# A change to a kernel

A Trainium2 kernel in raw Bass. Each change is traced through the code before it is run; then its result is given, and at the end why.

## The inputs

The reference program's inputs, by name, type and shape:

~~~text
x: float32 [32, 64, 256]
ctx_512: float32 [32, 1601, 64]
L0_xattn_Wq: float32 [256, 256]
L0_xattn_Wkv_expand: float32 [512, 64]
L0_xattn_Wout: float32 [256, 256]
L0_attn_Wq: float32 [256, 2048]
L0_attn_Wk: float32 [256, 512]
L0_attn_Wv: float32 [256, 512]
L0_attn_Wo: float32 [2048, 256]
L0_ffn_norm_w: float32 [256]
L0_ffn_w_gv: float32 [2048, 256]
L0_ffn_w_out: float32 [256, 1024]
~~~

## The kernel

This version passes the check below. Parts that the changes do not touch are left out, as marked.

~~~python
from contextlib import ExitStack
import numpy as np
import concourse.bass as bass
from concourse import mybir
F32 = mybir.dt.float32
F32R = mybir.dt.float32r
BF16 = mybir.dt.bfloat16
ALU = mybir.AluOpType
ACT = mybir.ActivationFunctionType
AX = mybir.AxisListType
ADD_ALL = bass.bass_isa.ReduceOp.add
P = 128
BATCH, SQ, D = 32, 64, 256
L = 64
ROWS = BATCH * SQ
TILES = ROWS // P
CT = 4
CHUNKS = TILES // CT
CR = CT * P
CB = CR // SQ
KD = D // P
XH, XD = 16, 16
OCT = 8
XV = XD + 1
AH, AG, AD = 16, 4, 128
PAIRS = AH // 2
GH = AH // AG
FH = 4 * D
FK = FH // P
EPS = 1e-5
QB = 127.0
ROUND = 1.5 * 2.0 ** 23
PIECE = 512
K_BANK = (0, 1, 3, 0)
V_BANK = (1, 3, 0, 1)
UN = 6
HN = 5
def build(nc, x, ctxT, x_wqT, x_wkT, x_wvT, x_woutT, a_wq, a_wk, a_wv, a_wo, f_norm, f_wgvT, f_woutT,
          c_ident, c_causal, c_cosq, c_cosk, out):
    es = ExitStack()
    with es:
        def sb(name, shape, dt=F32):
            return es.enter_context(nc.sbuf_tensor(name, shape, dt))
        def sem(name):
            return es.enter_context(nc.semaphore(name))
        xres = sb("xres", [P, TILES, D])
        ident = sb("ident", [P, P])
        ident_bf = sb("ident_bf", [P, P], BF16)
        causal = sb("causal", [P, SQ])
        cosq = sb("cosq", [P, SQ])
        cosk = sb("cosk", [P, SQ])
        power = sb("power", [P, 2 * CT])
        round_bias = sb("round_bias", [P, 1])
        bn = sb("bn", [P, CT, 6])
        mv_c = sb("mv_c", [P, CT, 2])
        carrier = sb("carrier", [P, 4 + CHUNKS])
        mv = sb("mv", [P, TILES, 2])
        veps = sb("veps", [P, 4, TILES])
        rstd = sb("rstd", [P, 4, TILES])
        hn = sb("hn", [P, CT, D])
        hT_hi = sb("hT_hi", [P, KD, CR], F32R)
        hT_lo = sb("hT_lo", [P, KD, CR], F32R)
        stage = sb("stage", [P, 2, PIECE])
# ... lines 64 to 69 left out
        wgv = sb("wgv", [P, KD, 2 * FH], BF16)
# ... lines 71 to 78 left out
        wscale = sb("wscale", [P, 2])
        winv = sb("winv", [P, 2])
        with ExitStack() as p1:
            def sb1(name, shape, dt=F32):
                return p1.enter_context(nc.sbuf_tensor(name, shape, dt))
# ... lines 84 to 95 left out
        with ExitStack() as p2:
            def sb2(name, shape, dt=F32):
                return p2.enter_context(nc.sbuf_tensor(name, shape, dt))
            kT = sb2("kT", [P, AG, CR])
            vpad = sb2("vpad", [P, 2, CT, AG * AD])
            oT_hi = sb2("oT_hi", [P, 2, GH, CR], F32R)
            oT_lo = sb2("oT_lo", [P, 2, GH, CR], F32R)
        with ExitStack() as p3:
            def sb3(name, shape, dt=F32):
                return p3.enter_context(nc.sbuf_tensor(name, shape, dt))
            norm_w = sb3("norm_w", [P, D])
            u_sb = sb3("u_sb", [P, 2, D])
            ur_sb = sb3("ur_sb", [P, 2, D])
            uq_sb = sb3("uq_sb", [P, 2, D], BF16)
            uT_sb = sb3("uT_sb", [P, 2, D], BF16)
            ln_sb = sb3("ln_sb", [P, 2, D])
            rowf = sb3("rowf", [P, 2, 8])
            silu = sb3("silu", [P, FH])
            hid = sb3("hid", [P, 2, FH])
            hidr = sb3("hidr", [P, 2, FH])
            hidq = sb3("hidq", [P, 2, FH], BF16)
            hidT = sb3("hidT", [P, 2, FH], BF16)
        psum = es.enter_context(nc.psum_tensor("psum", [P, 8, 512], F32))
        s_x = [sem(f"x_loaded{i}") for i in range(CHUNKS)]
# ... lines 120 to 123 left out
        s_pieceused = sem("piece_used")
        s_out = sem("output_stored")
        s_norm = sem("norm_weights_loaded")
# ... lines 127 to 139 left out
        s_rstd = sem("rstd_ready")
# ... lines 141 to 190 left out
        p2_ye = sem("p2_yT_in_sbuf")
        p2_yt = sem("p2_y_ready")
        p2_x = sem("p2_residual_updated")
        p3_u = sem("p3_row_steps")
        p3_t = sem("p3_rows_scaled")
        p3_q = sem("p3_rows_quantised")
        p3_qT = sem("p3_rows_transposed")
        p3_qe = sem("p3_rowsT_in_sbuf")
        p3_gv = sem("p3_gate_value_ready")
        p3_sg = sem("p3_silu_ready")
        p3_h = sem("p3_hidden_steps")
        p3_t2 = sem("p3_hidden_scaled")
        p3_q2 = sem("p3_hidden_quantised")
        p3_hT = sem("p3_hidden_transposed")
        p3_he = sem("p3_hiddenT_in_sbuf")
        p3_o = sem("p3_down_ready")
        p3_r = sem("p3_residual_steps")
        p3_y = sem("p3_output_ready")
# ... lines 209 to 212 left out
        s2_sb = sc_sb[:, 0, CR:2 * CR]
        yT_sb = sc_sb[:, 1, :].rearrange("p (c r) -> p c r", c=KD)
        pT2 = pT_sb[:, :, :].rearrange("p g (t n) -> p g t n", t=CT)
        def bank(i, n=1):
            return psum[:, i:i + n, :].rearrange("p b n -> p (b n)")
        def f32(ap):
            return ap.bitcast(F32)
        x_d = x.rearrange("(t p) c -> p t c", p=P)
        out_d = out.rearrange("(t p) c -> p t c", p=P)
        def k_on_p(w):
            return w.rearrange("(k p) n -> p k n", p=P)
        gv_flat = f_wgvT.rearrange("(p k) n -> p (k n)", p=P)
        fo_flat = f_woutT.rearrange("(p k) n -> p (k n)", p=P)
        wq_d, wk_d, wv_d, wo_d, gv_d, fo_d = (k_on_p(w) for w in (a_wq, a_wk, a_wv, a_wo, f_wgvT, f_woutT))
        def cols(dram, sbuf_list, k, n0):
            return dram[:, k, n0:n0 + PIECE], [t[:, k, n0:n0 + PIECE] for t in sbuf_list]
# ... lines 229 to 237 left out
        N_ATT, N_MLP = len(att_pieces), len(mlp_pieces)
        def transpose(dst, src, idn):
            return nc.tensor.matmul(dst, src, idn, start=True, stop=True, is_transpose=True)
        block = es.enter_context(nc.Block())
        @block.sync
        def _(sp):
            for c in range(CHUNKS):
                sp.dma_start(xres[:, c * CT:(c + 1) * CT, :],
                             x_d[:, c * CT:(c + 1) * CT, :]).then_inc(s_x[c], 16)
            def load_piece(i):
                if i >= 2:
                    sp.wait_ge(s_pieceused, i - 1)
                dst, src = stage[:, i % 2, :], (att_pieces + mlp_pieces)[i][0]
                if len(src.shape) == 3:
                    dst = dst.rearrange("p (k n) -> p k n", k=src.shape[1])
                sp.dma_start(dst, src).then_inc(s_piece[i % 2], 16)
            for c in range(CHUNKS):
                sp.wait_ge(p1_ke, c + 1)
                if c == 0:
                    sp.wait_ge(s_zero, 7)
                for h in range(OCT):
                    rows = slice(h * XD, (h + 1) * XD)
                    for m in range(KD):
                        sp.dma_start(kbd[rows, m, :, h, :],
                                     kraw[rows, m, :].rearrange("p (b k) -> p b k", b=CB)
                                     ).then_inc(p1_kbd, 16)
                for i in range(c * N_ATT // CHUNKS, (c + 1) * N_ATT // CHUNKS):
                    load_piece(i)
            for i in range(N_ATT, N_ATT + N_MLP):
                load_piece(i)
            sp.wait_ge(p2_x, TILES)
            sp.dma_start(norm_w[:, :], f_norm.to_broadcast([P, D])).then_inc(s_norm, 16)
            with sp.Fori(0, CHUNKS) as it:
                sp.wait_ge(p3_y, it * CT + CT)
                sp.dma_start(out_d[:, bass.ds(it * CT, CT), :],
                             xres[:, bass.ds(it * CT, CT), :]).then_inc(s_out, 16)
            sp.wait_ge(s_out, 16 * CHUNKS)
        @block.gpsimd
        def _(pool):
            pool.wait_ge(s_zero, 4)
            def inv_root(use, c, ready, n_uses=1):
                pool.wait_ge(s_mv, ready)
                sl = slice(c * CT, (c + 1) * CT)
                nc.gpsimd.tensor_tensor(rstd[:, use:use + n_uses, sl], veps[:, use:use + n_uses, sl],
                                        power[:, 0:n_uses * CT].rearrange("p (u t) -> p u t", u=n_uses),
                                        ALU.pow).then_inc(s_rstd, 1)
            def split(i):
                hi, lo = att_pieces[i][1]
                pool.wait_ge(s_piece[i % 2], 16 * (i // 2 + 1))
                nc.gpsimd.tensor_scalar(hi, stage[:, i % 2, :], 1.0, None, ALU.mult).then_inc(s_psplit, 1)
                pool.wait_ge(s_psplit, i + 1)
                nc.gpsimd.tensor_tensor(lo, stage[:, i % 2, :], f32(hi), ALU.subtract).then_inc(s_pieceused, 1)
            inv_root(0, 0, 1)
            for c in range(CHUNKS):
                for i in range(c * N_ATT // CHUNKS, (c + 1) * N_ATT // CHUNKS):
                    split(i)
                if c + 1 < CHUNKS:
                    inv_root(0, c + 1, 2 * c + 2)
                if c + 1 == CHUNKS:
                    pool.wait_ge(s_abs, 2 * CHUNKS)
                    nc.gpsimd.partition_all_reduce(wtot[:, :, :].rearrange("p w c -> p (w c)"),
                                                   wabs[:, :, :].rearrange("p w c -> p (w c)"),
                                                   P, ADD_ALL).then_inc(s_tot, 1)
                inv_root(1, c, min(2 * c + 3, 2 * CHUNKS))
            pool.wait_ge(s_scale, 1)
            for i, (src, (dst,), which) in enumerate(mlp_pieces):
                n, b = N_ATT + i, (N_ATT + i) % 2
                pool.wait_ge(s_piece[b], 16 * (n // 2 + 1))
                st = stage[:, b, :]
                nc.gpsimd.tensor_scalar(st, st, winv[:, which:which + 1], 1.0,
                                        ALU.mult, ALU.min).then_inc(s_pq, 1)
                pool.wait_ge(s_pq, 2 * i + 1)
                nc.gpsimd.tensor_scalar(st, st, -1.0, ROUND, ALU.max, ALU.add).then_inc(s_pq, 1)
                pool.wait_ge(s_pq, 2 * i + 2)
                nc.gpsimd.tensor_scalar(dst, st, -ROUND, None, ALU.add).then_inc(s_pieceused, 1)
            for c in range(CHUNKS):
                inv_root(2, c, 2 * CHUNKS + c + 1, n_uses=2)
            for t in range(TILES):
                i = t % 2
                pool.wait_ge(p3_u, UN * (t + 1))
                pool.wait_ge(s_rstd, 2 * CHUNKS + t // CT + 1)
                nc.gpsimd.tensor_scalar(ln_sb[:, i, :], xres[:, t, :], mv[:, t, 0:1], rstd[:, 2, t:t + 1],
                                        ALU.subtract, ALU.mult).then_inc(p3_r, 1)
                pool.wait_ge(p3_r, 2 * t + 1)
                nc.gpsimd.tensor_tensor(xres[:, t, :], xres[:, t, :], ln_sb[:, i, :],
                                        ALU.add).then_inc(p3_r, 1)
                pool.wait_ge(p3_t2, t + 1)
                if t >= 2:
                    pool.wait_ge(p3_hT, t - 1)
                nc.gpsimd.tensor_scalar(hidq[:, i, :], hidr[:, i, :], -ROUND, None,
                                        ALU.add).then_inc(p3_q2, 1)
        @block.scalar
        def _(act):
            for dst, src in ((ident, c_ident), (causal, c_causal), (cosq, c_cosq),
# ... lines 332 to 339 left out
            def load_ctx(c):
                act.dma_start(ctx_c[0:L, :], ctxT[:, bass.ds(c * CR, CR)]).then_inc(s_ctx, 16)
            def k_front(c):
                act.wait_ge(p1_k, c + 1)
                nc.scalar.copy(kraw[:, :, :], bank(0, 2)).then_inc(p1_ke, 1)
            def h_front(c):
                act.wait_ge(p1_hT, c + 1)
                nc.scalar.copy(hT_hi[:, :, :], bank(2, 2)).then_inc(p1_hi, 1)
            def q_front(c):
                act.wait_ge(p1_q, c + 1)
                nc.scalar.mul(qT_sb[:, :], bank(2, 2), XD ** -0.5).then_inc(p1_qe, 1)
            def phase_1(it, more):
                if more:
# ... lines 353 to 355 left out
                act.dma_start(kraw[:, :, :].rearrange("p k n -> p (k n)"),
                              gv_flat[:, bass.ds(it * 2 * PIECE, 2 * PIECE)]).then_inc(s_fpiece, 16)
                act.dma_start(fstage[:, :],
                              fo_flat[:, bass.ds(it * PIECE, PIECE)]).then_inc(s_fpiece, 16)
                def exp_scores(j):
                    act.wait_ge(p1_sh, it * CT + j + 1)
                    nc.scalar.activation(sc_sb[:, j % 2, :], sc_sb[:, j % 2, :],
                                         ACT.Exp).then_inc(p1_p, 1)
                def evacuate_probs(j):
                    act.wait_ge(p1_pT, it * CT + j + 1)
                    nc.scalar.copy(pT_sb[:, j % 2, :], bank(4, 2)).then_inc(p1_pe, 1)
                def evacuate_oT(j):
                    act.wait_ge(p1_oT, it * CT + j + 1)
                    nc.scalar.copy(xoT[:, :, :], psum[:, 7, D:2 * D]).then_inc(p1_oe, 1)
# ... lines 370 to 399 left out
            def h_front(c):
                act.wait_ge(p2_hT, c + 1)
                nc.scalar.copy(hT_hi[:, :, :], bank(0, 2)).then_inc(p2_hi, 1)
# ... lines 403 to 408 left out
            def phase_2(it, more):
                def softmax_and_probs(s):
                    act.wait_ge(p2_sh, it * PAIRS + s + 1)
                    nc.scalar.activation(s2_sb, s2_sb, ACT.Exp).then_inc(p2_e, 1)
                def evacuate_probs(s):
                    act.wait_ge(p2_pT, it * PAIRS + s + 1)
                    g, e = s // 2, s % 2
                    nc.scalar.copy(pT2[:, g % 2, :, e * P:(e + 1) * P],
                                   bank(2).rearrange("p (t n) -> p t n", t=CT)).then_inc(p2_pe, 1)
                def evacuate_o(g, t):
                    act.wait_ge(p2_o, (it * AG + g) * CT + t + 1)
                    nc.scalar.copy(oT_hi[:, g % 2, :, t * P:(t + 1) * P].rearrange("p h (b q) -> p h b q", b=2),
                                   bank(4 + t % 2).rearrange("p (b h q) -> p h b q", b=2, h=GH)
                                   ).then_inc(p2_oh, 1)
                def evacuate_scores(s):
                    act.wait_ge(p2_sT, it * PAIRS + s + 1)
                    nc.scalar.copy(sT_sb, bank(2)).then_inc(p2_se, 1)
                for s in range(PAIRS):
                    g = s // 2 - 1
                    if s >= 1:
                        softmax_and_probs(s - 1)
                    if s % 2 == 1 and g >= 0:
                        evacuate_o(g, 2)
                        evacuate_o(g, 3)
                    if s >= 1:
                        evacuate_probs(s - 1)
                    evacuate_scores(s)
                    if s % 2 == 0 and g >= 0:
                        evacuate_o(g, 0)
                        evacuate_o(g, 1)
                softmax_and_probs(PAIRS - 1)
                if more:
                    h_front(it + 1)
                evacuate_probs(PAIRS - 1)
                for t in range(CT):
                    evacuate_o(AG - 1, t)
                if more:
                    v_front(it + 1, 0)
                    v_front(it + 1, 1)
                act.wait_ge(p2_y, it + 1)
                nc.scalar.copy(yT_sb[:, :, :], bank(6, 2)).then_inc(p2_ye, 1)
                if more:
                    v_front(it + 1, 2)
                    v_front(it + 1, 3)
            act.wait_ge(p1_x, TILES)
            h_front(0)
            for j in range(CT):
# ... lines 456 to 458 left out
            phase_2(CHUNKS - 1, False)
            nc.scalar.preload_act_table(ACT.Silu)
            act.wait_ge(p2_x, TILES)
            with act.Fori(0, CHUNKS) as it:
                def scale_rows(j):
                    act.wait_ge(p3_u, (it * CT + j + 1) * UN)
                    nc.scalar.activation(ur_sb[:, j % 2, :], u_sb[:, j % 2, :], ACT.Identity,
                                         bias=round_bias[:, 0:1], scale=rowf[:, j % 2, 1:2]).then_inc(p3_t, 1)
                def evacuate_rowsT(j):
                    act.wait_ge(p3_qT, it * CT + j + 1)
                    nc.scalar.copy(uT_sb[:, j % 2, :], psum[:, 0, 0:P].bitcast(BF16)).then_inc(p3_qe, 1)
                def evacuate_hiddenT(j):
                    act.wait_ge(p3_hT, it * CT + j + 1)
                    nc.scalar.copy(hidT[:, j % 2, :], psum[:, 1, :].bitcast(BF16)).then_inc(p3_he, 1)
                for j in range(CT + 1):
                    if j == 0:
                        scale_rows(0)
                        evacuate_rowsT(0)
                    if j < CT:
                        act.wait_ge(p3_gv, it * CT + j + 1)
                        nc.scalar.activation(silu[:, :], bank(4, 2), ACT.Silu,
                                             scale=rowf[:, j % 2, 2:3]).then_inc(p3_sg, 1)
                    if j >= 1:
                        evacuate_hiddenT(j - 1)
                    if j + 1 < CT:
                        scale_rows(j + 1)
                        evacuate_rowsT(j + 1)
                    if j < CT:
                        act.wait_ge(p3_h, (it * CT + j + 1) * HN)
                        nc.scalar.activation(hidr[:, j % 2, :], hid[:, j % 2, :], ACT.Identity,
                                             bias=round_bias[:, 0:1], scale=rowf[:, j % 2, 5:6]
                                             ).then_inc(p3_t2, 1)
        @block.vector
        def _(dve):
            nc.vector.memset(xwk[:, :], 0.0).then_inc(s_zero, 1)
            nc.vector.memset(xwv[:, :], 0.0).then_inc(s_zero, 1)
            nc.vector.memset(ctx_c[:, :], 0.0).then_inc(s_zero, 1)
            nc.vector.memset(power[:, :], -0.5).then_inc(s_zero, 1)
            nc.vector.memset(round_bias[:, :], ROUND)
            nc.vector.memset(vbd[:, :, :, :, :], 0.0).then_inc(s_zero, 1)
            dve.wait_ge(s_zero, 5)
            nc.vector.memset(vbd[0:SQ, :, :, 0, XD:XV], 1.0)
            nc.vector.memset(vbd[SQ:P, :, :, 1, XD:XV], 1.0).then_inc(s_zero, 1)
            nc.vector.memset(kbd[:, :, :, :, :], 0.0).then_inc(s_zero, 1)
            dve.wait_ge(s_const, 16 * 4)
            nc.vector.tensor_copy(ident_bf[:, :], ident[:, :]).then_inc(s_set_dve, 1)
            dve.wait_ge(s_w1, 16 * 4)
            nc.vector.tensor_copy(xwq_hi[:, :, :], xwq_raw).then_inc(s_set_dve, 1)
            dve.wait_ge(s_set_dve, 2)
            nc.vector.tensor_tensor(xwq_lo[:, :, :], xwq_raw, f32(xwq_hi[:, :, :]),
                                    ALU.subtract).then_inc(s_set_dve, 1)
            def chunk_stats(use, first, n):
                for j in range(CT):
                    nc.vector.bn_stats(bn[:, j, :], xres[:, first + j, :]).then_inc(s_stat, 1)
                dve.wait_ge(s_stat, n * 2 * CT + CT)
                nc.vector.memset(carrier[:, 0:1], 0.0)
# ... lines 515 to 522 left out
                nc.vector.tensor_scalar(mv[:, bass.ds(first, CT), :], mv_c[:, :, :],
                                        1.0, None, ALU.mult).then_inc(s_mv, 1)
            def normalise(use, it, done):
                for j in range(CT):
                    nc.vector.tensor_scalar(hn[:, j, :], xres[:, it * CT + j, :],
                                            mv[:, it * CT + j, 0:1], rstd[:, use, bass.ds(it * CT + j, 1)],
                                            ALU.subtract, ALU.mult).then_inc(done, 1)
            def per_head(ap, n):
                return ap.unsqueeze(2).to_broadcast([P, ap.shape[1], n])
            def low_half(hi_ready, lo_ready, banks, c):
                dve.wait_ge(hi_ready, c + 1)
                nc.vector.tensor_tensor(hT_lo[:, :, :].rearrange("p k r -> p (k r)"), bank(banks, 2),
                                        f32(hT_hi[:, :, :]).rearrange("p k r -> p (k r)"),
                                        ALU.subtract).then_inc(lo_ready, 1)
            def v_front(c):
                dve.wait_ge(p1_v, c + 1)
# ... lines 539 to 566 left out
                def update_residual(j):
                    n = it * CT + j
                    dve.wait_ge(p1_y, n + 1)
                    nc.vector.tensor_tensor(xres[:, n, :], xres[:, n, :], psum[:, 7, 0:D],
                                            ALU.add).then_inc(p1_x, 1)
# ... lines 572 to 618 left out
            def per_batch(cos):
                return cos[:, :].unsqueeze(1).to_broadcast([P, CB, SQ])
            def k_front(c, g):
                dve.wait_ge(p2_k, c * AG + g + 1)
                nc.vector.tensor_tensor(kT[:, g, :].rearrange("p (b k) -> p b k", b=CB),
                                        bank(K_BANK[g]).rearrange("p (b k) -> p b k", b=CB),
                                        per_batch(cosk), ALU.mult).then_inc(p2_ke, 1)
            def phase_2(it, more):
# ... lines 627 to 649 left out
                    def rows(ap):
                        return ap[:, g % 2, :, t * P:(t + 1) * P].rearrange("p h (b q) -> p h b q", b=2)
# ... lines 652 to 654 left out
                for i in range(PAIRS):
# ... lines 656 to 666 left out
                    if more and i == PAIRS - 2:
                        dve.wait_ge(s_rstd, 2 * CHUNKS)
                        normalise(1, it + 1, p2_hn)
                softmax(PAIRS - 1)
# ... lines 671 to 683 left out
                for j in range(CT):
                    n = it * CT + j
                    nc.vector.tensor_tensor(xres[:, n, :], xres[:, n, :],
                                            psum[:, 2 + j // 2, (j % 2) * D:(j % 2 + 1) * D],
                                            ALU.add).then_inc(p2_x, 1)
                dve.wait_ge(p2_x, it * CT + CT)
                nc.vector.memset(carrier[:, 2:3], 0.0)
                chunk_stats(2, it * CT, it + 2 * CHUNKS)
            dve.wait_ge(s_rstd, 2 * CHUNKS)
            normalise(1, 0, p2_hn)
            low_half(p2_hi, p2_lo, 0, 0)
# ... lines 695 to 697 left out
                phase_2(it, True)
            phase_2(CHUNKS - 1, False)
            dve.wait_ge(s_norm, 16)
            with dve.Fori(0, CHUNKS) as it:
                dve.wait_ge(s_rstd, it + 2 * CHUNKS + 1)
                def row_factors(amax, scale, alpha, which, sem_, base):
                    dve.wait_ge(sem_, base)
                    nc.vector.tensor_scalar(amax, amax, 1e-5, 1.0 / QB, ALU.max, ALU.mult).then_inc(sem_, 1)
                    dve.wait_ge(sem_, base + 1)
                    nc.vector.reciprocal(scale, amax).then_inc(sem_, 1)
                    nc.vector.tensor_scalar(alpha, amax, wscale[:, which:which + 1], None,
                                            ALU.mult).then_inc(sem_, 1)
                def norm_rows(j):
                    n, i = it * CT + j, j % 2
                    nc.vector.tensor_scalar(u_sb[:, i, :], xres[:, n, :], mv[:, n, 0:1],
                                            rstd[:, 3, bass.ds(n, 1)], ALU.subtract, ALU.mult).then_inc(p3_u, 1)
                    dve.wait_ge(p3_u, n * UN + 1)
                    nc.vector.tensor_tensor(u_sb[:, i, :], u_sb[:, i, :], norm_w[:, :],
                                            ALU.mult).then_inc(p3_u, 1)
                    dve.wait_ge(p3_u, n * UN + 2)
                    nc.vector.tensor_reduce(rowf[:, i, 0:1], u_sb[:, i, :], AX.X, ALU.max,
                                            apply_absolute_value=True).then_inc(p3_u, 1)
                    row_factors(rowf[:, i, 0:1], rowf[:, i, 1:2], rowf[:, i, 2:3], 0, p3_u, n * UN + 3)
                def round_rows(j):
                    dve.wait_ge(p3_t, it * CT + j + 1)
                    nc.vector.tensor_scalar(uq_sb[:, j % 2, :], ur_sb[:, j % 2, :], -ROUND, None,
                                            ALU.add).then_inc(p3_q, 1)
                def hidden(j):
                    n, i = it * CT + j, j % 2
                    dve.wait_ge(p3_sg, n + 1)
                    nc.vector.scalar_tensor_tensor(hid[:, i, :], bank(2, 2), rowf[:, i, 2:3], silu[:, :],
                                                   ALU.mult, ALU.mult).then_inc(p3_h, 1)
                    dve.wait_ge(p3_h, n * HN + 1)
                    nc.vector.tensor_reduce(rowf[:, i, 4:5], hid[:, i, :], AX.X, ALU.max,
                                            apply_absolute_value=True).then_inc(p3_h, 1)
                    row_factors(rowf[:, i, 4:5], rowf[:, i, 5:6], rowf[:, i, 6:7], 1, p3_h, n * HN + 2)
                def finish(j):
                    n, i = it * CT + j, j % 2
                    dve.wait_ge(p3_o, n + 1)
                    dve.wait_ge(p3_r, 2 * n + 2)
                    nc.vector.scalar_tensor_tensor(xres[:, n, :], psum[:, 6, 0:D], rowf[:, i, 6:7],
                                                   xres[:, n, :], ALU.mult, ALU.add).then_inc(p3_y, 1)
                norm_rows(0)
                round_rows(0)
                for j in range(CT):
                    if j + 1 < CT:
                        norm_rows(j + 1)
                    hidden(j)
                    if j + 1 < CT:
                        round_rows(j + 1)
                    if j >= 1:
                        finish(j - 1)
                finish(CT - 1)
        @block.tensor
        def _(pe):
            def three_passes(dst, w_hi, w_lo, m_hi, m_lo, k, nk=KD):
                nc.tensor.matmul(dst, w_hi, m_hi, start=k == 0, stop=False)
                nc.tensor.matmul(dst, w_lo, m_hi, start=False, stop=False)
                return nc.tensor.matmul(dst, w_hi, m_lo, start=False, stop=k == nk - 1)
# ... lines 757 to 889 left out
            def phase_2(it, more):
# ... lines 891 to 1010 left out
                last.then_inc(p2_yt, 1)
            pe.wait_ge(s_pieceused, N_ATT)
            pe.wait_ge(s_set_dve, 4)
            pe.wait_ge(p1_x, TILES)
            transpose_rows(0, 0, p2_hn, p2_hT)
            pe.wait_ge(p2_lo, 1)
# ... lines 1017 to 1030 left out
                phase_2(it, True)
            phase_2(CHUNKS - 1, False)
            pe.wait_ge(s_pieceused, N_ATT + N_MLP)
            with pe.Fori(0, CHUNKS) as it:
                def transpose_rows_q(j):
                    pe.wait_ge(p3_q, it * CT + j + 1)
                    for k in range(KD):
                        last = transpose(psum[:, 0, k * P // 2:(k + 1) * P // 2].bitcast(BF16),
                                         uq_sb[:, j % 2, k * P:(k + 1) * P], ident_bf[:, :])
                    last.then_inc(p3_qT, 1)
                def gate_value(j):
                    pe.wait_ge(p3_qe, it * CT + j + 1)
                    if j >= 1:
                        pe.wait_ge(p3_sg, it * CT + j)
                        pe.wait_ge(p3_h, (it * CT + j - 1) * HN + 1)
                    for c in (2, 3, 0, 1):
                        for k in range(KD):
                            last = nc.tensor.matmul(bank(2 + c), uT_sb[:, j % 2, k * P:(k + 1) * P],
                                                    wgv[:, k, c * 512:(c + 1) * 512],
                                                    start=k == 0, stop=k == KD - 1)
                    last.then_inc(p3_gv, 1)
                def transpose_hidden(j):
                    pe.wait_ge(p3_q2, it * CT + j + 1)
                    for k in range(FK):
                        last = transpose(psum[:, 1, k * P // 2:(k + 1) * P // 2].bitcast(BF16),
                                         hidq[:, j % 2, k * P:(k + 1) * P], ident_bf[:, :])
                    last.then_inc(p3_hT, 1)
                def down(j):
                    pe.wait_ge(p3_he, it * CT + j + 1)
                    if j >= 1:
                        pe.wait_ge(p3_y, it * CT + j)
                    for k in range(FK):
                        last = nc.tensor.matmul(psum[:, 6, 0:D], hidT[:, j % 2, k * P:(k + 1) * P],
                                                wdown[:, k, :], start=k == 0, stop=k == FK - 1)
                    last.then_inc(p3_o, 1)
                transpose_rows_q(0)
                for j in range(CT):
                    gate_value(j)
                    if j >= 1:
                        transpose_hidden(j - 1)
                    if j + 1 < CT:
                        transpose_rows_q(j + 1)
                    if j >= 1:
                        down(j - 1)
                transpose_hidden(CT - 1)
                down(CT - 1)
def _constants():
    f32 = np.float32
    keys, parts = np.arange(SQ), np.arange(P)
    causal = np.where(keys[None, :] <= (parts % SQ)[:, None], f32(0), np.finfo(f32).min).astype(f32)
    inv = (f32(1.0) / f32(10000.0) ** (np.arange(0, AD, 2, dtype=f32) / f32(AD))).astype(f32)
    freqs = keys.astype(f32)[None, :] * np.concatenate([inv, inv])[:, None]
    cos = np.cos(freqs).astype(f32)
    return {"c_ident": np.eye(P, dtype=f32), "c_causal": causal, "c_cosq": cos,
            "c_cosk": (cos * f32(2.0 * AD ** -0.5)).astype(f32)}
def kernel(x, ctx_512, L0_xattn_Wq, L0_xattn_Wkv_expand, L0_xattn_Wout, L0_attn_Wq, L0_attn_Wk, L0_attn_Wv,
# ... lines 1087 to 1108 left out
    args = [nc.dram_tensor(k, v.shape, F32, kind="ExternalInput").ap() for k, v in arrays.items()]
    out = nc.dram_tensor("out", (ROWS, D), F32, kind="ExternalOutput").ap()
# ... lines 1111 to 1114 left out
~~~

## The check

Each version is built for the chip and then run in the instruction-level simulator with its race detector on. The run must end, and the outputs must be finite and agree with the reference within bounds. A version can fail by a data race, a semaphore race, a deadlock, NaN or inf, wrong values, a read of memory that it has not written, or a refusal by the build. The simulator fills memory that was never written with NaN and refuses most reads of bytes that still belong to an earlier tile.

## Change 1, to the kernel above

~~~diff
--- before.py
+++ after.py
@@ -27,14 +27,16 @@
 GH = AH // AG
 FH = 4 * D
 FK = FH // P
+HALF = FH // 2
 EPS = 1e-5
 QB = 127.0
+H0_MAX, H1_MAX, STEP, INV, WORTH = 0, 1, 2, 4, 6
 ROUND = 1.5 * 2.0 ** 23
 PIECE = 512
 K_BANK = (0, 1, 3, 0)
 V_BANK = (1, 3, 0, 1)
-UN = 6
-HN = 5
+U = 4
+FACTORS = 3
 def build(nc, x, ctxT, x_wqT, x_wkT, x_wvT, x_woutT, a_wq, a_wk, a_wv, a_wo, f_norm, f_wgvT, f_woutT,
           c_ident, c_causal, c_cosq, c_cosk, out):
     es = ExitStack()
@@ -51,6 +53,7 @@
         cosk = sb("cosk", [P, SQ])
         power = sb("power", [P, 2 * CT])
         round_bias = sb("round_bias", [P, 1])
+        unround_bias = sb("unround_bias", [P, 1])
         bn = sb("bn", [P, CT, 6])
         mv_c = sb("mv_c", [P, CT, 2])
         carrier = sb("carrier", [P, 4 + CHUNKS])
@@ -100,20 +103,15 @@
             vpad = sb2("vpad", [P, 2, CT, AG * AD])
             oT_hi = sb2("oT_hi", [P, 2, GH, CR], F32R)
             oT_lo = sb2("oT_lo", [P, 2, GH, CR], F32R)
+            norm_w = sb2("norm_w", [P, D])
+            uT_sb = sb2("uT_sb", [P, 2, D], BF16)
+            rowf = sb2("rowf", [P, U, 8])
         with ExitStack() as p3:
             def sb3(name, shape, dt=F32):
                 return p3.enter_context(nc.sbuf_tensor(name, shape, dt))
-            norm_w = sb3("norm_w", [P, D])
-            u_sb = sb3("u_sb", [P, 2, D])
-            ur_sb = sb3("ur_sb", [P, 2, D])
-            uq_sb = sb3("uq_sb", [P, 2, D], BF16)
-            uT_sb = sb3("uT_sb", [P, 2, D], BF16)
-            ln_sb = sb3("ln_sb", [P, 2, D])
-            rowf = sb3("rowf", [P, 2, 8])
-            silu = sb3("silu", [P, FH])
+            silu = sb3("silu", [P, 2, HALF])
             hid = sb3("hid", [P, 2, FH])
             hidr = sb3("hidr", [P, 2, FH])
-            hidq = sb3("hidq", [P, 2, FH], BF16)
             hidT = sb3("hidT", [P, 2, FH], BF16)
         psum = es.enter_context(nc.psum_tensor("psum", [P, 8, 512], F32))
         s_x = [sem(f"x_loaded{i}") for i in range(CHUNKS)]
@@ -191,16 +189,19 @@
         p2_ye = sem("p2_yT_in_sbuf")
         p2_yt = sem("p2_y_ready")
         p2_x = sem("p2_residual_updated")
-        p3_u = sem("p3_row_steps")
-        p3_t = sem("p3_rows_scaled")
-        p3_q = sem("p3_rows_quantised")
+        p3_n = sem("p3_rows_centred")
+        p3_u = sem("p3_rows_weighted")
+        p3_um = sem("p3_rows_max_ready")
+        p3_f = sem("p3_factor_steps")
+        p3_t = sem("p3_rows_rounded")
         p3_qT = sem("p3_rows_transposed")
         p3_qe = sem("p3_rowsT_in_sbuf")
         p3_gv = sem("p3_gate_value_ready")
         p3_sg = sem("p3_silu_ready")
-        p3_h = sem("p3_hidden_steps")
-        p3_t2 = sem("p3_hidden_scaled")
-        p3_q2 = sem("p3_hidden_quantised")
+        p3_h = sem("p3_hidden_ready")
+        p3_hm = sem("p3_hidden_max_ready")
+        p3_mm = sem("p3_hidden_max_joined")
+        p3_t2 = sem("p3_hidden_rounded")
         p3_hT = sem("p3_hidden_transposed")
         p3_he = sem("p3_hiddenT_in_sbuf")
         p3_o = sem("p3_down_ready")
@@ -213,12 +214,20 @@
         s2_sb = sc_sb[:, 0, CR:2 * CR]
         yT_sb = sc_sb[:, 1, :].rearrange("p (c r) -> p c r", c=KD)
         pT2 = pT_sb[:, :, :].rearrange("p g (t n) -> p g t n", t=CT)
+        u_sb = hn
+        ur_sb = stage[:, 0, :].rearrange("p (i d) -> p i d", i=2)
+        ln_sb = stage[:, 1, :].rearrange("p (i d) -> p i d", i=2)
         def bank(i, n=1):
             return psum[:, i:i + n, :].rearrange("p b n -> p (b n)")
         def f32(ap):
             return ap.bitcast(F32)
         x_d = x.rearrange("(t p) c -> p t c", p=P)
         out_d = out.rearrange("(t p) c -> p t c", p=P)
+        def steps(c):
+            peeled = isinstance(c, int)
+            return range(-3 if peeled and c == 0 else 0, CT + 2 if peeled and c == CHUNKS - 1 else CT)
+        def has(c, o):
+            return not isinstance(c, int) or 0 <= c * CT + o < TILES
         def k_on_p(w):
             return w.rearrange("(k p) n -> p k n", p=P)
         gv_flat = f_wgvT.rearrange("(p k) n -> p (k n)", p=P)
@@ -312,20 +321,17 @@
                 nc.gpsimd.tensor_scalar(dst, st, -ROUND, None, ALU.add).then_inc(s_pieceused, 1)
             for c in range(CHUNKS):
                 inv_root(2, c, 2 * CHUNKS + c + 1, n_uses=2)
+            pool.wait_ge(s_norm, 16)
             for t in range(TILES):
                 i = t % 2
-                pool.wait_ge(p3_u, UN * (t + 1))
-                pool.wait_ge(s_rstd, 2 * CHUNKS + t // CT + 1)
+                pool.wait_ge(p3_n, t + 1)
+                nc.gpsimd.tensor_tensor(u_sb[:, t % U, :], u_sb[:, t % U, :], norm_w[:, :],
+                                        ALU.mult).then_inc(p3_u, 1)
                 nc.gpsimd.tensor_scalar(ln_sb[:, i, :], xres[:, t, :], mv[:, t, 0:1], rstd[:, 2, t:t + 1],
                                         ALU.subtract, ALU.mult).then_inc(p3_r, 1)
                 pool.wait_ge(p3_r, 2 * t + 1)
                 nc.gpsimd.tensor_tensor(xres[:, t, :], xres[:, t, :], ln_sb[:, i, :],
                                         ALU.add).then_inc(p3_r, 1)
-                pool.wait_ge(p3_t2, t + 1)
-                if t >= 2:
-                    pool.wait_ge(p3_hT, t - 1)
-                nc.gpsimd.tensor_scalar(hidq[:, i, :], hidr[:, i, :], -ROUND, None,
-                                        ALU.add).then_inc(p3_q2, 1)
         @block.scalar
         def _(act):
             for dst, src in ((ident, c_ident), (causal, c_causal), (cosq, c_cosq),
@@ -459,35 +465,63 @@
             phase_2(CHUNKS - 1, False)
             nc.scalar.preload_act_table(ACT.Silu)
             act.wait_ge(p2_x, TILES)
-            with act.Fori(0, CHUNKS) as it:
-                def scale_rows(j):
-                    act.wait_ge(p3_u, (it * CT + j + 1) * UN)
-                    nc.scalar.activation(ur_sb[:, j % 2, :], u_sb[:, j % 2, :], ACT.Identity,
-                                         bias=round_bias[:, 0:1], scale=rowf[:, j % 2, 1:2]).then_inc(p3_t, 1)
-                def evacuate_rowsT(j):
-                    act.wait_ge(p3_qT, it * CT + j + 1)
-                    nc.scalar.copy(uT_sb[:, j % 2, :], psum[:, 0, 0:P].bitcast(BF16)).then_inc(p3_qe, 1)
-                def evacuate_hiddenT(j):
-                    act.wait_ge(p3_hT, it * CT + j + 1)
-                    nc.scalar.copy(hidT[:, j % 2, :], psum[:, 1, :].bitcast(BF16)).then_inc(p3_he, 1)
-                for j in range(CT + 1):
-                    if j == 0:
-                        scale_rows(0)
-                        evacuate_rowsT(0)
-                    if j < CT:
-                        act.wait_ge(p3_gv, it * CT + j + 1)
-                        nc.scalar.activation(silu[:, :], bank(4, 2), ACT.Silu,
-                                             scale=rowf[:, j % 2, 2:3]).then_inc(p3_sg, 1)
-                    if j >= 1:
+            act.wait_ge(s_pieceused, N_ATT + N_MLP)
+            def phase_3(c):
+                def round_rows(o):
+                    t = c * CT + o
+                    act.wait_ge(p3_f, FACTORS * t + 2)
+                    if has(c, o - 2):
+                        act.wait_ge(p3_qT, t - 1)
+                    nc.scalar.activation(ur_sb[:, o % 2, :], u_sb[:, o % U, :], ACT.Identity,
+                                         bias=round_bias[:, 0:1],
+                                         scale=rowf[:, (o - 2) % U, INV:INV + 1]).then_inc(p3_t, 1)
+                def evacuate_rowsT(o):
+                    t = c * CT + o
+                    act.wait_ge(p3_qT, t + 1)
+                    if has(c, o - 2):
+                        act.wait_ge(p3_gv, 2 * t - 2)
+                    nc.scalar.activation(uT_sb[:, o % 2, :], psum[:, 6, 0:D], ACT.Identity,
+                                         bias=unround_bias[:, 0:1]).then_inc(p3_qe, 1)
+                def gate(o, h):
+                    t = c * CT + o
+                    act.wait_ge(p3_gv, 2 * t + h + 1)
+                    if has(c, o - 1):
+                        act.wait_ge(p3_h, 2 * t + h - 1)
+                    nc.scalar.activation(silu[:, h, :], bank(2 * h), ACT.Silu,
+                                         scale=rowf[:, (o - 2) % U, WORTH:WORTH + 1]).then_inc(p3_sg, 1)
+                def round_hidden(o):
+                    t = c * CT + o
+                    act.wait_ge(p3_f, FACTORS * t + 2 * FACTORS + 2)
+                    if has(c, o - 2):
+                        act.wait_ge(p3_hT, t - 1)
+                    i = o % 2
+                    nc.scalar.activation(hidr[:, i, :], hid[:, i, :], ACT.Identity,
+                                         bias=round_bias[:, 0:1],
+                                         scale=rowf[:, o % U, INV + 1:INV + 2]).then_inc(p3_t2, 1)
+                def evacuate_hiddenT(o):
+                    t = c * CT + o
+                    act.wait_ge(p3_hT, t + 1)
+                    if has(c, o - 2):
+                        act.wait_ge(p3_o, t - 1)
+                    nc.scalar.activation(hidT[:, o % 2, :], bank(4, 2), ACT.Identity,
+                                         bias=unround_bias[:, 0:1]).then_inc(p3_he, 1)
+                for j in steps(c):
+                    if has(c, j - 1):
+                        round_hidden(j - 1)
+                    if has(c, j):
+                        gate(j, 0)
+                    if has(c, j + 1):
+                        round_rows(j + 1)
+                    if has(c, j):
+                        gate(j, 1)
+                    if has(c, j + 1):
+                        evacuate_rowsT(j + 1)
+                    if has(c, j - 1):
                         evacuate_hiddenT(j - 1)
-                    if j + 1 < CT:
-                        scale_rows(j + 1)
-                        evacuate_rowsT(j + 1)
-                    if j < CT:
-                        act.wait_ge(p3_h, (it * CT + j + 1) * HN)
-                        nc.scalar.activation(hidr[:, j % 2, :], hid[:, j % 2, :], ACT.Identity,
-                                             bias=round_bias[:, 0:1], scale=rowf[:, j % 2, 5:6]
-                                             ).then_inc(p3_t2, 1)
+            phase_3(0)
+            with act.Fori(1, CHUNKS - 1) as it:
+                phase_3(it)
+            phase_3(CHUNKS - 1)
         @block.vector
         def _(dve):
             nc.vector.memset(xwk[:, :], 0.0).then_inc(s_zero, 1)
@@ -495,6 +529,7 @@
             nc.vector.memset(ctx_c[:, :], 0.0).then_inc(s_zero, 1)
             nc.vector.memset(power[:, :], -0.5).then_inc(s_zero, 1)
             nc.vector.memset(round_bias[:, :], ROUND)
+            nc.vector.memset(unround_bias[:, :], -ROUND)
             nc.vector.memset(vbd[:, :, :, :, :], 0.0).then_inc(s_zero, 1)
             dve.wait_ge(s_zero, 5)
             nc.vector.memset(vbd[0:SQ, :, :, 0, XD:XV], 1.0)
@@ -698,56 +733,78 @@
                 phase_2(it, True)
             phase_2(CHUNKS - 1, False)
             dve.wait_ge(s_norm, 16)
-            with dve.Fori(0, CHUNKS) as it:
-                dve.wait_ge(s_rstd, it + 2 * CHUNKS + 1)
-                def row_factors(amax, scale, alpha, which, sem_, base):
-                    dve.wait_ge(sem_, base)
-                    nc.vector.tensor_scalar(amax, amax, 1e-5, 1.0 / QB, ALU.max, ALU.mult).then_inc(sem_, 1)
-                    dve.wait_ge(sem_, base + 1)
-                    nc.vector.reciprocal(scale, amax).then_inc(sem_, 1)
-                    nc.vector.tensor_scalar(alpha, amax, wscale[:, which:which + 1], None,
-                                            ALU.mult).then_inc(sem_, 1)
-                def norm_rows(j):
-                    n, i = it * CT + j, j % 2
-                    nc.vector.tensor_scalar(u_sb[:, i, :], xres[:, n, :], mv[:, n, 0:1],
-                                            rstd[:, 3, bass.ds(n, 1)], ALU.subtract, ALU.mult).then_inc(p3_u, 1)
-                    dve.wait_ge(p3_u, n * UN + 1)
-                    nc.vector.tensor_tensor(u_sb[:, i, :], u_sb[:, i, :], norm_w[:, :],
-                                            ALU.mult).then_inc(p3_u, 1)
-                    dve.wait_ge(p3_u, n * UN + 2)
-                    nc.vector.tensor_reduce(rowf[:, i, 0:1], u_sb[:, i, :], AX.X, ALU.max,
-                                            apply_absolute_value=True).then_inc(p3_u, 1)
-                    row_factors(rowf[:, i, 0:1], rowf[:, i, 1:2], rowf[:, i, 2:3], 0, p3_u, n * UN + 3)
-                def round_rows(j):
-                    dve.wait_ge(p3_t, it * CT + j + 1)
-                    nc.vector.tensor_scalar(uq_sb[:, j % 2, :], ur_sb[:, j % 2, :], -ROUND, None,
-                                            ALU.add).then_inc(p3_q, 1)
-                def hidden(j):
-                    n, i = it * CT + j, j % 2
-                    dve.wait_ge(p3_sg, n + 1)
-                    nc.vector.scalar_tensor_tensor(hid[:, i, :], bank(2, 2), rowf[:, i, 2:3], silu[:, :],
-                                                   ALU.mult, ALU.mult).then_inc(p3_h, 1)
-                    dve.wait_ge(p3_h, n * HN + 1)
-                    nc.vector.tensor_reduce(rowf[:, i, 4:5], hid[:, i, :], AX.X, ALU.max,
-                                            apply_absolute_value=True).then_inc(p3_h, 1)
-                    row_factors(rowf[:, i, 4:5], rowf[:, i, 5:6], rowf[:, i, 6:7], 1, p3_h, n * HN + 2)
-                def finish(j):
-                    n, i = it * CT + j, j % 2
-                    dve.wait_ge(p3_o, n + 1)
-                    dve.wait_ge(p3_r, 2 * n + 2)
-                    nc.vector.scalar_tensor_tensor(xres[:, n, :], psum[:, 6, 0:D], rowf[:, i, 6:7],
-                                                   xres[:, n, :], ALU.mult, ALU.add).then_inc(p3_y, 1)
-                norm_rows(0)
-                round_rows(0)
-                for j in range(CT):
-                    if j + 1 < CT:
-                        norm_rows(j + 1)
-                    hidden(j)
-                    if j + 1 < CT:
-                        round_rows(j + 1)
-                    if j >= 1:
-                        finish(j - 1)
-                finish(CT - 1)
+            def phase_3(c):
+                def centre_rows(o):
+                    t = c * CT + o
+                    dve.wait_ge(s_rstd, c + o // CT + 2 * CHUNKS + 1)
+                    if has(c, o - U):
+                        dve.wait_ge(p3_t, t - U + 1)
+                    nc.vector.tensor_scalar(u_sb[:, o % U, :], xres[:, t, :], mv[:, t, 0:1],
+                                            rstd[:, 3, bass.ds(t, 1)], ALU.subtract,
+                                            ALU.mult).then_inc(p3_n, 1)
+                def rows_max(o):
+                    t = c * CT + o
+                    dve.wait_ge(p3_u, t + 1)
+                    nc.vector.tensor_reduce(rowf[:, (o - 2) % U, STEP:STEP + 1], u_sb[:, o % U, :],
+                                            AX.X, ALU.max, apply_absolute_value=True).then_inc(p3_um, 1)
+                def hidden(o, h):
+                    t = c * CT + o
+                    dve.wait_ge(p3_sg, 2 * t + h + 1)
+                    if h == 0:
+                        dve.wait_ge(p3_f, FACTORS * t + 3)
+                    hs = slice(h * HALF, (h + 1) * HALF)
+                    nc.vector.scalar_tensor_tensor(hid[:, o % 2, hs], bank(2 * h + 1),
+                                                   rowf[:, (o - 2) % U, WORTH:WORTH + 1],
+                                                   silu[:, h, :], ALU.mult, ALU.mult).then_inc(p3_h, 1)
+                def hidden_max(o, h):
+                    t = c * CT + o
+                    dve.wait_ge(p3_h, 2 * t + h + 1)
+                    nc.vector.tensor_reduce(rowf[:, o % U, H0_MAX + h:H0_MAX + h + 1],
+                                            hid[:, o % 2, h * HALF:(h + 1) * HALF],
+                                            AX.X, ALU.max, apply_absolute_value=True).then_inc(p3_hm, 1)
+                def finish(o):
+                    t = c * CT + o
+                    dve.wait_ge(p3_o, t + 1)
+                    dve.wait_ge(p3_r, 2 * t + 2)
+                    nc.vector.scalar_tensor_tensor(xres[:, t, :], psum[:, 7, 0:D],
+                                                   rowf[:, o % U, WORTH + 1:WORTH + 2],
+                                                   xres[:, t, :], ALU.mult, ALU.add).then_inc(p3_y, 1)
+                for j in steps(c):
+                    n, f = c * CT + j, rowf[:, j % U, :]
+                    rows, hid_rows = has(c, j + 2), has(c, j)
+                    if hid_rows:
+                        hidden(j, 0)
+                        hidden_max(j, 0)
+                    if rows:
+                        rows_max(j + 2)
+                    if hid_rows:
+                        hidden(j, 1)
+                        hidden_max(j, 1)
+                    if has(c, j + 3):
+                        centre_rows(j + 3)
+                    if hid_rows:
+                        dve.wait_ge(p3_hm, 2 * n + 2)
+                        nc.vector.tensor_tensor(f[:, STEP + 1:STEP + 2], f[:, H0_MAX:H0_MAX + 1],
+                                                f[:, H1_MAX:H1_MAX + 1], ALU.max).then_inc(p3_mm, 1)
+                    if has(c, j - 2):
+                        finish(j - 2)
+                    if not (rows or hid_rows):
+                        continue
+                    a, b = (0 if rows else 1), (2 if hid_rows else 1)
+                    if rows:
+                        dve.wait_ge(p3_um, n + 3)
+                    if hid_rows:
+                        dve.wait_ge(p3_mm, n + 1)
+                    nc.vector.tensor_scalar(f[:, STEP + a:STEP + b], f[:, STEP + a:STEP + b], 1e-5, 1.0 / QB,
+                                            ALU.max, ALU.mult).then_inc(p3_f, 1)
+                    dve.wait_ge(p3_f, FACTORS * n + 2 * FACTORS + 1)
+                    nc.vector.reciprocal(f[:, INV + a:INV + b], f[:, STEP + a:STEP + b]).then_inc(p3_f, 1)
+                    nc.vector.tensor_tensor(f[:, WORTH + a:WORTH + b], f[:, STEP + a:STEP + b],
+                                            wscale[:, a:b], ALU.mult).then_inc(p3_f, 1)
+            phase_3(0)
+            with dve.Fori(1, CHUNKS - 1) as it:
+                phase_3(it)
+            phase_3(CHUNKS - 1)
         @block.tensor
         def _(pe):
             def three_passes(dst, w_hi, w_lo, m_hi, m_lo, k, nk=KD):
@@ -1031,49 +1088,62 @@
                 phase_2(it, True)
             phase_2(CHUNKS - 1, False)
             pe.wait_ge(s_pieceused, N_ATT + N_MLP)
-            with pe.Fori(0, CHUNKS) as it:
-                def transpose_rows_q(j):
-                    pe.wait_ge(p3_q, it * CT + j + 1)
+            def phase_3(c):
+                def transpose_rounded_rows(o):
+                    t = c * CT + o
+                    pe.wait_ge(p3_t, t + 1)
+                    if has(c, o - 1):
+                        pe.wait_ge(p3_qe, t)
                     for k in range(KD):
-                        last = transpose(psum[:, 0, k * P // 2:(k + 1) * P // 2].bitcast(BF16),
-                                         uq_sb[:, j % 2, k * P:(k + 1) * P], ident_bf[:, :])
+                        last = transpose(psum[:, 6, k * P:(k + 1) * P],
+                                         ur_sb[:, o % 2, k * P:(k + 1) * P], ident[:, :])
                     last.then_inc(p3_qT, 1)
-                def gate_value(j):
-                    pe.wait_ge(p3_qe, it * CT + j + 1)
-                    if j >= 1:
-                        pe.wait_ge(p3_sg, it * CT + j)
-                        pe.wait_ge(p3_h, (it * CT + j - 1) * HN + 1)
-                    for c in (2, 3, 0, 1):
+                def gate_value(o, h):
+                    t = c * CT + o
+                    if h == 0:
+                        pe.wait_ge(p3_qe, t + 1)
+                    if has(c, o - 1):
+                        pe.wait_ge(p3_h, 2 * t + h - 1)
+                    for b, c0 in ((2 * h, FH), (2 * h + 1, 0)):
+                        c0 += h * HALF
                         for k in range(KD):
-                            last = nc.tensor.matmul(bank(2 + c), uT_sb[:, j % 2, k * P:(k + 1) * P],
-                                                    wgv[:, k, c * 512:(c + 1) * 512],
+                            last = nc.tensor.matmul(bank(b), uT_sb[:, o % 2, k * P:(k + 1) * P],
+                                                    wgv[:, k, c0:c0 + HALF],
                                                     start=k == 0, stop=k == KD - 1)
                     last.then_inc(p3_gv, 1)
-                def transpose_hidden(j):
-                    pe.wait_ge(p3_q2, it * CT + j + 1)
+                def transpose_hidden(o):
+                    t = c * CT + o
+                    pe.wait_ge(p3_t2, t + 1)
+                    if has(c, o - 1):
+                        pe.wait_ge(p3_he, t)
                     for k in range(FK):
-                        last = transpose(psum[:, 1, k * P // 2:(k + 1) * P // 2].bitcast(BF16),
-                                         hidq[:, j % 2, k * P:(k + 1) * P], ident_bf[:, :])
+                        last = transpose(psum[:, 4 + k // 4, (k % 4) * P:(k % 4 + 1) * P],
+                                         hidr[:, o % 2, k * P:(k + 1) * P], ident[:, :])
                     last.then_inc(p3_hT, 1)
-                def down(j):
-                    pe.wait_ge(p3_he, it * CT + j + 1)
-                    if j >= 1:
-                        pe.wait_ge(p3_y, it * CT + j)
+                def down(o):
+                    t = c * CT + o
+                    pe.wait_ge(p3_he, t + 1)
+                    if has(c, o - 1):
+                        pe.wait_ge(p3_y, t)
                     for k in range(FK):
-                        last = nc.tensor.matmul(psum[:, 6, 0:D], hidT[:, j % 2, k * P:(k + 1) * P],
+                        last = nc.tensor.matmul(psum[:, 7, 0:D], hidT[:, o % 2, k * P:(k + 1) * P],
                                                 wdown[:, k, :], start=k == 0, stop=k == FK - 1)
                     last.then_inc(p3_o, 1)
-                transpose_rows_q(0)
-                for j in range(CT):
-                    gate_value(j)
-                    if j >= 1:
+                for j in steps(c):
+                    if has(c, j):
+                        gate_value(j, 0)
+                    if has(c, j - 2):
+                        down(j - 2)
+                    if has(c, j):
+                        gate_value(j, 1)
+                    if has(c, j + 1):
+                        transpose_rounded_rows(j + 1)
+                    if has(c, j - 1):
                         transpose_hidden(j - 1)
-                    if j + 1 < CT:
-                        transpose_rows_q(j + 1)
-                    if j >= 1:
-                        down(j - 1)
-                transpose_hidden(CT - 1)
-                down(CT - 1)
+            phase_3(0)
+            with pe.Fori(1, CHUNKS - 1) as it:
+                phase_3(it)
+            phase_3(CHUNKS - 1)
 def _constants():
     f32 = np.float32
     keys, parts = np.arange(SQ), np.arange(P)
~~~

### Trace

1. Diff in order.
 - Constants: HALF=512, rowf columns H0_MAX..WORTH (0,1,2,4,6), U=4, FACTORS=3.
 - `unround_bias` is added. `norm_w`, `uT_sb` and `rowf` [P,4,8] move to p2. p3 keeps silu, hid, hidr and hidT.
 - The p3_* semaphores are renamed. `u_sb = hn`, and `ur_sb` and `ln_sb` lie in `stage`. `steps` and `has` are new.
 - Pool: takes the norm_w multiply and loses the hidq rounding and the s_rstd wait.
 - ACT: phase_3 is peeled, with round_rows, evacuate_rowsT, gate, round_hidden and evacuate_hiddenT.
 - DVE: adds the `unround_bias` memset and a joined factor computation on p3_f.
 - PE: fp32 transposes into bank 6 and banks 4-5, gate_value in halves on banks 0-3, down in bank 7.

2. Do the loop trips match? CHUNKS=4, TILES=16. `steps(0)` is -3..3, `Fori(1, 3)` gives chunks 1 and 2 with j 0..3, and `steps(3)` is 0..5. Tile 0 is centred at j=-3, its max and factors come at j=-2, and it is transposed at j=-1. Finish of tiles 14 and 15 falls at j=4 and 5 of chunk 3. Every tile is served once. Since CT = U = 4, the modulo slots agree between chunks.

3. Do the p3_f counts fit? Step n=-3 hits `continue`. Step -2 is first, and its wait is 3(-2)+6+1 = 1. Step n therefore leaves 3n+7 (STEP), 3n+8 (INV) and 3n+9 (WORTH). Rows t use step t-2: INV at 3t+2, WORTH at 3t+3. Hidden t: INV at 3t+8, which is `FACTORS * t + 2 * FACTORS + 2`. The numbers agree. At n=-2 and -1, a,b = 0,1, and at n=14 and 15 they are 1,2, so no unwritten column is read.

4. rowf slots: rows t use (t-2)%4, hidden t uses t%4. Slot 0 at step 4 overwrites what step 0 wrote. Its readers after step 0 are round_rows(2), gate(2), hidden(2), round_hidden(0) and finish(0). The ACT readers precede gate(4,0), whose p3_sg the DVE awaits in hidden(4,0) before the factor writes. hidden(2) and finish(0) ran at DVE step 2. The reuse is ordered.

5. Aliases. `hn` was read by PE transposes whose results the DVE consumed before its last p2_x. ACT waits `s_pieceused, N_ATT + N_MLP` before writing ur_sb in stage. ln_sb is written by Pool, itself the last reader of stage, after its wait on p3_n, which follows the DVE's wait on s_rstd and so Pool's `inv_root(2, ...)`, issued behind those reads. centre_rows(t) waits p3_t at t-3, so tile t-4 has been rounded out of its slot. Pool multiplies u_sb after p3_n, and rows_max waits p3_u. The write of xres by Pool comes after p3_n, when the DVE has read it. rstd for Pool is covered because the DVE waited s_rstd before p3_n.

6. norm_w: SP loads after p2_x = 16, and Pool now has `pool.wait_ge(s_norm, 16)`. unround_bias has no increment of its own, but s_zero increments follow it on the DVE and long chains precede its use. The p2 growth is 1024+1024+128 bytes, while the p3 tensors (24 KiB) fit inside the 56 KiB of kT, vpad, oT_hi and oT_lo. They do not reach norm_w. The total cannot be formed, and the growth is small.

7. PSUM. gate_value(t,h) waits p3_h at 2t+h-1, so hidden(t-1,h) has read bank 2h+1 and, through p3_sg, gate(t-1,h) has read bank 2h. Bank 6: p3_qe at t. Banks 4-5: p3_he at t. Bank 7: p3_y at t. First use after phase 2: PE needs p3_t, which follows p3_f, which follows the DVE's last reads of banks 2-3. Phase 2's own PE body is partly left out. The fp32 transposes have fp32 outputs, each region within one bank. Values 1.5·2^23+n pass a transpose unchanged, and subtracting ROUND gives small integers exact in bf16.

8. Deadlock? At step j, PE's down(j-2) needs p3_he of tile j-2 (ACT step j-1) and finish(j-3) (DVE step j-1). ACT round_hidden(j-1) needs the factors of DVE step j-1. ACT gate(j,1) needs gate_value(j,1), behind down(j-2), which has what it needs. DVE centre_rows(j+3) needs round_rows(j-1), earlier on ACT. No cycle appears.

9. Which wait covers the WORTH column that ACT reads? `gate` reads `rowf[:, (o - 2) % U, WORTH:WORTH + 1]` after `act.wait_ge(p3_gv, 2 * t + h + 1)` only. Its value is complete at p3_f = 3t+3. Middle tile t=5: ACT step 5 runs round_hidden(4) first, waiting p3_f ≥ 3·4+8 = 20, and 3·5+3 = 18 is covered. For t=1, round_hidden(0) waits 8, against 6 needed: covered.

10. Tile t=0: at j=0 of chunk 0, `has(0, -1)` is false, so round_hidden is skipped. The only earlier ACT wait on p3_f is round_rows(0), at 2, the reciprocal. The write of rowf[:, 2, 6] by `nc.vector.tensor_tensor(f[:, WORTH + a...` increments p3_f to 3. The chain into gate(0,0) is p3_f ≥ 2, p3_t ≥ 1, p3_qT ≥ 1, p3_qe ≥ 1, p3_gv ≥ 1. Could PE bring in a later DVE event? gate_value(0,0) waits only p3_qe, its p3_h wait being under `has(c, o - 1)`, false. Transposing row tile 0 waits p3_t alone. evacuate_rowsT(0) adds none. So nothing carries the third increment to ACT. The removed scale_rows waited `UN` = 6 steps, alpha included. hidden(0,0) on the DVE waits 3, but comes after p3_sg and does not guard the ACT read. gate(0,0) thus reads a DVE write with no ordering edge.

11. The far end may have a sibling. finish(15) reads WORTH+1 of slot 3, complete at 54, while p3_t2 rests on p3_f ≥ 53 and step 16 has no factor wait. It is same-engine, with finish(14) between, and the Trainium skill says one intervening DVE op removed the stale read in its measurement. This is weaker evidence than step 10.

12. Remaining reuse. hid(t) is overwritten after p3_sg of gate(t,0), behind round_hidden(t-1) on ACT's strict FIFO. uT_sb waits p3_gv at 2t-2, hidT waits p3_o at t-1, and hidr and ur_sb wait p3_hT and p3_qT at t-1. These hold.

13. Weighing: counts, slots, banks and aliases close. The cross-engine read of WORTH for tile 0 has no edge on any schedule, though in time the write would long be finished, so values would be right. A detector that judges by ordering should report it before anything else. The forecast is a data race on rowf, ACT gate(0,0) against the DVE tensor_tensor.

Verdict before the run: it fails with a data race (chance of passing: 24 in 100).

### Result

The version failed with a data race.

~~~text
RaceCondition: Single-core race (core 0)
READ(rowf) without proper synchronization with prior op WRITE(rowf) which is DVE instruction #636, but this READ is only synchronized with DVE instructions through #635.
Prior Instruction I-2271 : DVE TensorTensor out=[dt.float32@rowf_set+22:[[32, 128], [1, 1]]] in=[dt.float32@rowf_set+18:[[32, 128], [1, 1]], dt.float32@wscale_set:[[2, 128], [1, 1]]] op=AluOpType.mult  update:S[p3_factor_steps]++1
Current Instruction I-907 : ACT Activation wait:S[p3_gate_value_ready]>=1 out=[dt.float32@silu_set:[[1024, 128], [1, 512]]] in=[dt.float32@psum_set:[[4096, 128], [1, 512]], 0, dt.float32@rowf_set+22:[[32, 128], [1, 1]], 0] func=ActivationFunctionType.Silu  update:S[p3_silu_ready]++1
~~~

## Trying a fix

Step 10 found it: DVE #636 writes `rowf_set+22`, tile 0's WORTH, as p3_f's third increment; the ACT Silu has only #635, the second. Each `WORTH` reader should wait for its write: `gate` for `FACTORS * t + 3`, and step 11's sibling `finish(15)` for 54.

~~~diff
--- before.py
+++ after.py
@@ -485,4 +485,6 @@
                 def gate(o, h):
                     t = c * CT + o
+                    if h == 0:
+                        act.wait_ge(p3_f, FACTORS * t + 3)
                     act.wait_ge(p3_gv, 2 * t + h + 1)
                     if has(c, o - 1):
@@ -765,4 +767,5 @@
                 def finish(o):
                     t = c * CT + o
+                    dve.wait_ge(p3_f, FACTORS * t + 3 * FACTORS)
                     dve.wait_ge(p3_o, t + 1)
                     dve.wait_ge(p3_r, 2 * t + 2)
~~~

Gate 0 now waits for 3, the write that the message names, and strict ACT order carries that to half 1. Row factors of tile t come at DVE step t-2 and need nothing from gate(t), so no cycle arises. Finish(t) runs at step t+2, when its count 3t+9 has already been issued, 54 for tile 15. No memory is added. The remaining risk is a later race that this one hid, perhaps against a left-out line. Chance of passing: 83 in 100.

The patched version passed the check.

The run confirms that the edge for tile 0 closes the reported race; the patched version was not run on a chip. The `gate` hunk cures it and makes `gate(0, 0)` wait for the WORTH write; from tile 1 on it repeats order already there. The `finish` hunk adds no order, for tile 15 either: `down(15)` already waits for the `p3_y` of `finish(14)`, which VectorE issues after the WORTH+1 write, and `finish(15)` waits for `p3_o`. Waiting for `FACTORS * t + 3` in `round_rows` was another place.

## Why change 1 failed

The deciding rule, that a read must be synchronised with the prior write, comes from the message. A wait for a smaller count does not reach the later increment. Before the change, the full count `UN`, the WORTH write included, protected the read.

The overview page of the Trainium skill likewise calls unsynchronised access by two engines a real hazard. On a chip, nothing in the code guarantees the order. The [P,1] write directly follows the reciprocal, while the read comes after transposes, an evacuation and matmuls, so stale data is unlikely; not run.

The trace in hindsight. The trace's forecast was right, and step 10 decided it. One detail of step 9 is false: it says that `gate` reads after the `p3_gv` wait "only", but from tile 1 on `act.wait_ge(p3_h, 2 * t + h - 1)` stands there too. That wait covers the column as well, since `hidden(t-1, 0)` follows the factor writes of step t-2 on VectorE; the conclusion for those tiles holds. Step 9's counts are right. Step 11's doubt about `finish(15)` was unfounded: `down(15)` also waits for `p3_y` at 15, the increment of `finish(14)`, which follows the WORTH+1 write on VectorE, and `finish(15)` waits for `p3_o` of `down(15)`. Steps 5 and 7 touch left-out phase 2 lines, and step 7 says so; the pass shows that the checker found no fault there.

To carry over. When a reader's wait for the full count of several results on one semaphore is replaced by waits for part of that count, check for each cross-engine reader that some wait covers the write of the column it reads: a wait that reaches that write's increment, or one, perhaps on another semaphore, for a later compute instruction of the writing engine. Do this especially for the peeled first tile, where waits guarded by an earlier tile vanish.
